# A change to a kernel

A Trainium2 kernel in raw Bass. Each change is traced through the code before it is run; then its result is given, and at the end why.

## The inputs

From the reference program:

~~~python
kernel_name = 'mk_sandwich_d2_jaxref_r4_96a8b0'
~~~

The reference program's inputs, by name, type and shape:

~~~text
L0_attn_x: float32 [2, 2048, 256]
L0_attn_w_attn: float32 [768, 256]
L0_attn_w_proj: float32 [256, 256]
L0_ffn_gate_w: float32 [8, 256]
L0_ffn_w1: float32 [8, 256, 704]
L0_ffn_w2: float32 [8, 704, 256]
L0_ffn_w3: float32 [8, 256, 704]
L0_ffn_sw1: float32 [256, 384]
L0_ffn_sw2: float32 [384, 256]
L0_ffn_sw3: float32 [256, 384]
L1_attn_Wq: float32 [256, 256]
L1_attn_Wk: float32 [256, 256]
L1_attn_Wv: float32 [256, 256]
L1_attn_Wo: float32 [256, 256]
L1_attn_G1: float32 [256, 16]
L1_attn_G2: float32 [16, 256]
L1_attn_gamma: float32 [256]
L1_attn_beta: float32 [256]
L1_attn_theta: float32 [16, 1, 16]
L1_ffn_wf: float32 [256, 256]
L1_ffn_uf: float32 [256, 256]
L1_ffn_bf: float32 [256]
L1_ffn_wi: float32 [256, 256]
L1_ffn_ui: float32 [256, 256]
L1_ffn_bi: float32 [256]
L1_ffn_wc: float32 [256, 256]
L1_ffn_uc: float32 [256, 256]
L1_ffn_bc: float32 [256]
L1_ffn_wo: float32 [256, 256]
L1_ffn_uo: float32 [256, 256]
L1_ffn_bo: float32 [256]
L1_ffn_in_c: float32 [256]
~~~

## The kernel

This version passes the check below. Parts that the changes do not touch are left out, as marked.

~~~python
from contextlib import ExitStack, contextmanager
import numpy as np
import concourse.bass as bass
from concourse import mybir
P = 128
F32 = mybir.dt.float32
F16 = mybir.dt.float16
I32 = mybir.dt.int32
ALU = mybir.AluOpType
ACT = mybir.ActivationFunctionType
AX_X = mybir.AxisListType.X
LANES = (0, 1)
# ... lines 13 to 18 stand in the diff
        def sb(name, shape, dt=F32):
            return stack.enter_context(nc.sbuf_tensor(f"{phase}_{name}", list(shape), dt))
        def ps(name, shape):
            return stack.enter_context(nc.psum_tensor(f"{phase}_{name}", list(shape), F32))
        yield sb, ps
def bc(ap, dim, n):
    return ap.unsqueeze(dim).broadcast_to([*ap.shape[:dim], n, *ap.shape[dim:]])
def chunks(ap, k):
    return ap.rearrange("p (k n) -> p k n", k=k)
def kcn(a):
    return a.rearrange("(k p) n -> p k n", p=P)
def semaphores(nc, phase, names):
    return {n: nc.alloc_semaphore(f"{phase}_{n}") for n in names.split()}
# ... lines 32 to 36 left out
def rows(dr, i):
    return dr[i * P:(i + 1) * P, :]
# ... lines 39 to 46 left out
def ln_rstd(e, S, tag, i, ln, half):
    e.wait_ge(S[f"mv{tag}"], i + 1)
    e.tensor_scalar(ln.ve[:], ln.mv[:, 1:2], LN_EPS, None, ALU.add).then_inc(S[f"ve{tag}"], 1)
    e.wait_ge(S[f"ve{tag}"], i + 1)
    if i >= 2:
        e.wait_ge(S[f"ln{tag}"], i - 1)
    e.tensor_tensor(ln.rstd[:], ln.ve[:], half, ALU.pow).then_inc(S[f"rs{tag}"], 1)
# ... lines 54 to 60 stand in the diff
        "ident": np.eye(P),
        "half": np.full((P, 1), -0.5),
        "head_of_16": (p % 64 // 16)[:, None] == np.arange(4),
        "before": p[:, None] < p[None, :],
        "ones": np.ones((P, P)),
        "rank": np.tile(experts - np.arange(experts), (P, 1)),
        "goes_on": np.tile(t > 0, (P, 1)),
        "one_e": np.ones((P, experts)),
        "slot": np.tile(np.arange(slots), (P, 1)),
        "token": p[:, None] + P * np.arange(nt)[None, :] - T // 2,
        "causal": p[:, None] <= p[None, :],
        "row": np.tile(p, (P, 1)),
    }
class Loads:
    def __init__(self, nc, name, pairs):
        self.pairs, self.sem = pairs, nc.alloc_semaphore(name)
    def start(self, e):
        for dst, src in self.pairs:
            e.dma_start(dst, src).then_inc(self.sem, 16)
    def wait(self, e):
        e.wait_ge(self.sem, 16 * len(self.pairs))
def build(nc, A, dram):
    T, C = A["x"].shape
    KC = C // P
# ... lines 85 to 91 stand in the diff
    tables = dram("tables", [T // 2, 2 * C], F32)
    with ExitStack() as keep:
        def sb(name, shape, dt=F32):
            return keep.enter_context(nc.sbuf_tensor(name, list(shape), dt))
        lay = const_layout(T, C, HEADS, E, SLOTS)
        consts = sb("consts", [P, sum(v.shape[1] for v in lay.values())])
        K, at = {}, 0
        for n, v in lay.items():
            K[n] = consts[:, at:at + v.shape[1]]
# ... lines 101 to 113 stand in the diff
            assert E * KC == pieces and E * KF % pieces == 0
            def w13_piece(t):
                n, dst = F // P * P, w13[:, t // KC, t % KC, :]
                first, second = (rows(A["w13"], t + (t // KC + part) * KC) for part in range(2))
                return (dst[:, 0:F], first), (dst[:, F:2 * F - n], second[:, n:F]), (dst[:, 2 * F - n:2 * F], second[:, 0:n])
            def w2_piece(w2, t):
                n = E * KF // pieces
                return (w2[:, t * n:(t + 1) * n, :],
                        A["w2"][t * n * P:(t + 1) * n * P, :].rearrange("(k p) n -> p k n", p=P))
# ... lines 123 to 139 stand in the diff
    RX, RO = 8, 4
    F = A["sw1"].shape[1]
    KF = F // P
    R = 2 * P
# ... lines 144 to 148 left out
    ident, gate = K["ident"], Sw["gateT"]
    outs = " ".join(f"out{r}" for r in range(RO))
    S = semaphores(nc, "wa", f"xa0 xa1 {outs} xno0 xno1 xts0 xts1 w13 set vb_set mv1 rs1 ap1 xnTp xnT k q v k1 km kmg"
                             " qT vb S mx sub exp pTp pTa pTb pv rec yn yTp yT z st2 mv2 ve2 rs2 ln2 xo mv3 rs3 ap3"
                             " x1p x1T lgp lg")
    V = semaphores(nc, "sr", "xt0 xt1 xt2 ha hb hc ga gb gT y yo yst0 yst1 w2"
                             " v e0 e1 x0 x1 pt zero eq hot token rows mm src idx")
    lead = [nc.alloc_semaphore(f"lead{L}") for L in LANES]
    with memory(nc, "wa") as (sb, ps):
# ... lines 158 to 172 left out
        bS, bP, bY = ps("S", [P, KC, 512]), ps("P", [P, 2, 512]), ps("Y", [P, 512])
        bxk, bqv, bZ = ps("xk", [P, 512]), ps("qv", [P, 512]), ps("Z", [P, 512])
    w2 = keep.enter_context(nc.sbuf_tensor("w2", [P, E * (A["w2"].shape[0] // E // P), C], F32))
    slots = [{"xa": keep.enter_context(nc.sbuf_tensor(f"slot_xa{L}", [P, C], F32)),
              "idx": keep.enter_context(nc.sbuf_tensor(f"slot_idx{L}", [P, 1], I32))} for L in LANES]
    bA, bB, bC, bR, pfx, ptot, psrc = bqv, bxk, bS[:, 0], bS[:, 1], bP[:, 0], bP[:, 1], bY
    with memory(nc, "sr") as (sb, ps):
        sw1, sw3, sw2 = (Sw[n] for n in ("sw1", "sw3", "sw2"))
        XT = [Sw[f"xt{r}"] for r in range(3)]
        GT, YO = ([Sw[f"{n}{L}"] for L in LANES] for n in ("g", "yo"))
        m1, m2, top = sb("m1", [P, NT]), sb("m2", [P, NT]), sb("top", [P, NT])
        eq, ex = sb("eq", [P, NT, E]), sb("ex", [P, NT, E])
        pick = [sb("pick0", [P, NT, E]), sb("pick1", [P, NT, E])]
        rest, rs, dm = sb("rest", [P, NT, E]), sb("rs", [P, NT]), sb("dm", [P, NT])
# ... lines 187 to 200 stand in the diff
    for sem in cleared:
        nc.release_semaphore(sem)
    la_tensor, la_vector, la_scalar, la_gpsimd, la_sync, Z = then_attention(X)
    S3 = bS[:].rearrange("p r (h k) -> p (r h) k", k=WIN)
    Y = bY[:, 0:HEADS * (D + 1)]
# ... lines 206 to 216 left out
    def load_tokens(e, g):
# ... lines 218 to 221 left out
        e.dma_start(XT[g % 3][:], kcn(xn1T)[:, :, row0(g):row0(g) + R]).then_inc(V[f"xt{g % 3}"], 16)
    def store_shared(e, g):
        e.wait_ge(V["yo"], g + 1)
        e.dma_start(ysh[row0(g):row0(g) + R, :].rearrange("(q p) c -> p q c", p=P),
                    YO[g % 2][:]).then_inc(V[f"yst{g % 2}"], 16)
    def sync(e):
        for s in range(STEPS):
            for i in tile(s, 0, NT):
# ... lines 230 to 233 left out
                e.dma_start(XA[i % RX][:], rows(A["x"], i)).then_inc(S[f"xa{i % 2}"], 16)
                if i >= 2 and i % 2 == 0 or i == NT - 1:
                    for dst, src in w13_piece((i - 1) // 2):
                        e.dma_start(dst, src).then_inc(S["w13"], 16)
# ... lines 238 to 241 left out
            for i in tile(s, 7, NT):
                e.wait_ge(S["ap3"], i + 1)
                e.dma_start(rows(xn1, i), B[i % 2]["xn1"][:]).then_inc(S[f"xno{i % 2}"], 16)
            for i in tile(s, 8, NT):
                e.wait_ge(S["x1T"], i + 1)
                e.dma_start(kcn(xn1T)[:, :, i * P:(i + 1) * P], B[i % 2]["x1T"][:]).then_inc(S[f"xts{i % 2}"], 16)
            for i in tile(s, 5, NT):
                e.wait_ge(S["xo"], i + 1)
                e.dma_start(rows(x1, i), XO[i % RO][:]).then_inc(S[f"out{i % RO}"], 16)
# ... lines 251 to 256 left out
        e.wait_ge(S["w13"], 48 * (NT // 2))
# ... lines 258 to 263 left out
        for q in range(EARLY, NG + 2):
            for p in range((q - EARLY) * 2, min((q - EARLY + 1) * 2, PIECES)):
                e.dma_start(*w2_piece(w2, p)).then_inc(V["w2"], 16)
            for g in tile(q, -3, NG):
                load_tokens(e, g)
            for g in tile(q, 2, NG):
                store_shared(e, g)
# ... lines 271 to 279 stand in the diff
            o = e.matmul(out, w[:, k, f * P:(f + 1) * P], XT[g % 3][:, k, :], start=(k == 0), stop=(k == KC - 1))
        return o
    def units(e, g):
        e.wait_ge(V[f"xt{g % 3}"], 16 * (g // 3 + 1))
# ... lines 284 to 290 left out
        if g >= 1:
            e.wait_ge(V["gT"], g)
# ... lines 293 to 296 left out
        up(e, sw3, 2, g, bB[:, R:2 * R]).then_inc(V["hb"], 1)
# ... lines 298 to 302 left out
    def result(e, g):
        e.wait_ge(V["gT"], g + 1)
        if g >= 1:
            e.wait_ge(V["yo"], g)
# ... lines 307 to 319 left out
    def tensor(e):
        first.wait(e)
        for s in range(STEPS):
# ... lines 323 to 337 left out
            for i in tile(s, 4, NT):
# ... lines 339 to 344 left out
                for b in range(NB):
                    at = pair_at(b)
# ... lines 347 to 431 left out
        for q in range(EARLY, NG + 1):
# ... lines 433 to 444 left out
            if q == 3:
                others.wait(e)
                e.wait_ge(V["v"], 15)
                e.matmul(pfx[:, 0:E * NT], K["before"], flat, start=True, stop=True)
                e.matmul(ptot[:, 0:E * NT], K["ones"], flat, start=True, stop=True).then_inc(V["pt"], 1)
# ... lines 450 to 458 stand in the diff
        def then(o):
            nonlocal n
            n += 1
            o.then_inc(V["v"], 1)
            e.wait_ge(V["v"], n)
# ... lines 464 to 466 left out
            then(e.tensor_tensor(eq[:], eq[:], bc(K["rank"], 1, NT), ALU.mult))
# ... lines 468 to 473 left out
        def weigh():
            e.tensor_tensor(ex[:], logits[:], bc(m1[:], 2, E), ALU.subtract).then_inc(V["x0"], 1)
# ... lines 476 to 478 left out
            e.tensor_tensor(dm[:], m2[:], m1[:], ALU.subtract).then_inc(V["x1"], 1)
            e.wait_ge(V["e1"], 1)
            then(e.tensor_tensor(weight[:, 1, :], dm[:], weight[:, 0, :], ALU.mult))
            then(e.tensor_tensor(mask[:], pick[0][:].rearrange("p t e -> p e t"),
                                 pick[1][:].rearrange("p t e -> p e t"), ALU.add))
        def count():
            e.wait_ge(V["pt"], 1)
# ... lines 486 to 500 stand in the diff
                then(e.tensor_reduce(top[:], eq[:], AX_X, ALU.add))
                then(e.tensor_copy(place[:, k, :], top[:]))
                then(e.tensor_scalar(pi[:], place[:, k, :], P - 1, None, ALU.bitwise_and))
                then(e.tensor_copy(row[:, k, :], pi[:]))
# ... lines 505 to 513 stand in the diff
            e.wait_ge(V["ga"], g + 1)
            e.wait_ge(V["gb"], g + 1)
            e.wait_ge(V["hc"], g + 1)
            gt = GT[g % 2]
            e.tensor_tensor(gt[:, 2], gt[:, 2], bB[:, R:2 * R], ALU.mult)
            e.tensor_tensor(gt[:, 0:2], gt[:, 0:2], chunks(bC[:], 2), ALU.mult).then_inc(V["gT"], 1)
        def one_hot_groups(groups):
            for m in groups:
# ... lines 522 to 524 left out
                e.tensor_tensor(d["eq"][:], bc(K["slot"], 1, Q), bc(slot[:, k, t:t + Q], 2, SLOTS),
                                ALU.is_equal).then_inc(V["eq"], 1)
# ... lines 527 to 530 left out
                e.tensor_tensor(d["r"][:], bc(K["row"], 1, Q), bc(row[:, k, t:t + Q], 2, P),
                                ALU.is_equal).then_inc(V["rows"], 1)
        e.memset(B[0]["vb"][:], 0.0).then_inc(S["set"], 1)
        for s in range(STEPS):
            if s == 2:
                first.wait(e)
# ... lines 537 to 616 left out
    def scalar(e):
# ... lines 618 to 633 left out
        for s in range(STEPS):
# ... lines 635 to 678 left out
            for i in tile(s, 3, NT):
# ... lines 680 to 682 left out
                e.copy(B[i % 2]["pT"][:, 0:4, :], chunks(bP[:, 0], 4)).then_inc(S["pTa"], 1)
            for i in tile(s, 4, NT):
# ... lines 685 to 687 left out
                e.copy(B[i % 2]["yT"][:], chunks(bZ[:, 0:C], KC)).then_inc(S["yT"], 1)
# ... lines 689 to 694 left out
        for q in range(EARLY, NG + 1):
            for g in tile(q, 0, NG):
                silu(g)
            if q == NG:
                e.wait_ge(V["src"], 1)
                e.wait_ge(S["w13"], 48 * (NT // 2))
# ... lines 701 to 703 left out
            if q == 2:
                e.wait_ge(V["x0"], 1)
                e.activation(ex[:], ex[:], ACT.Exp).then_inc(V["e0"], 1)
                e.wait_ge(V["x1"], 1)
                e.activation(dm[:], dm[:], ACT.Exp).then_inc(V["e1"], 1)
# ... lines 709 to 717 stand in the diff
        first.wait(e)
        for s in range(STEPS):
            for i in tile(s, 5, NT):
                ln_rstd(e, S, 2, i, B[i % 2]["ln2"], K["half"])
            for i in tile(s, 2, NT):
# ... lines 723 to 726 left out
                e.tensor_tensor(d["km"][:, 1], bc(d["k1"][:], 1, HC), bc(K["head_of_16"], 2, P),
                                ALU.mult).then_inc(S["kmg"], 1)
            for i in tile(s, 5, NT):
# ... lines 730 to 733 left out
                e.tensor_tensor(XO[i % RO][:], B[i % 2]["zn"][:], XA[i % RX][:], ALU.add).then_inc(S["xo"], 1)
# ... lines 735 to 739 left out
        for m in range(G):
            d = hot[m % 2]
            e.wait_ge(V["eq"], m + 1)
# ... lines 743 to 745 left out
            e.tensor_tensor(d["s"][:], d["eq"][:], bc(token[:], 2, SLOTS), ALU.mult).then_inc(V["hot"], 1)
            if m % 2:
                e.wait_ge(V["hot"], m + 1)
                e.tensor_scalar(token[:], token[:], float(Q * P), None, ALU.add).then_inc(V["token"], 1)
# ... lines 750 to 752 left out
        for i in LANES:
            e.tensor_copy(slots[i]["idx"][:], source[:, i:i + 1]).then_inc(V["idx"], 1)
            e.wait_ge(V["idx"], i + 1)
            e.indirect_dma_start(slots[i]["xa"][:], None, xn1,
                                 bass.IndirectOffsetOnAxis(ap=slots[i]["idx"][:, 0:1], axis=0)).then_inc(lead[i], 16)
        ex_gpsimd(e, 2, 4)
        for n in ("h1", "si1", "g1"):
            e.wait_ge(X[n], 1)
        e.wait_ge(X["wb"], 2)
# ... lines 762 to 768 stand in the diff
        block.scalar(scalar)
        block.vector(vector)
        block.gpsimd(gpsimd)
        block.tensor(tensor)
    finish(nc, {f"ex_{n}": v for n, v in X.items()} | {f"la_{n}": v for n, v in Z.items()})
def shared_space(W, space, A, C, KC):
    KF, EW, R, lane = A["sw1"].shape[1] // P, A["gateT"].shape[1], 2 * P, space.shape[1] // 2
    for at, names in ((0, (("gateT", KC, EW), ("xt1", KC, R), ("xt2", KC, R), ("g0", KF, R))),
# ... lines 777 to 780 left out
        assert at <= 2 * lane
TWO_PI = 2 * np.pi
TURN_HI = 6.28125
TURN_MID = float(np.float32(round((TWO_PI - TURN_HI) * 2 ** 21) / 2 ** 21))
# ... lines 785 to 811 stand in the diff
                e.wait_ge(S["idx"], i - 1)
                e.indirect_dma_start(d["xa"][:], None, xn1,
                                     bass.IndirectOffsetOnAxis(ap=d["idx"][:, 0:1], axis=0)).then_inc(S[f"xa{i % 2}"], 16)
        def sync(e, i0, i1):
# ... lines 816 to 822 stand in the diff
                e.wait_ge(S["cst"], 16 * TURNS)
        def fetch(e, i, k, done):
            if i >= 2:
                e.wait_ge(S["h1"], i - 1)
            if i == 1:
                e.wait_ge(V["yo"], NG)
                for L in LANES:
                    e.wait_ge(V[f"yst{L}"], 16 * (NG // 2))
            x = e.value_load(expert[0:1, i:i + 1], min_val=0, max_val=E - 1)
            dst, src = lane_w[:, i % 2, k:k + 1], w13[:, bass.ds(x, 1), k, :]
            (e.tensor_copy(dst, src) if k else e.copy(dst, src)).then_inc(S[done], 1)
        def up(e, i, at, out):
# ... lines 835 to 843 stand in the diff
                            e.wait_ge(S["wa"], i + 1)
                            e.wait_ge(S["wb"], i + 1)
                        if i >= 1:
                            e.wait_ge(S[f"g{half}"], i)
# ... lines 848 to 853 left out
                        o.then_inc(S[f"h{half}"], 1)
                    if half == 0:
                        for i in tile(s, 1, SLOTS):
                            d = B[i % 2]
                            e.wait_ge(S[f"xa{i % 2}"], 16 * (i // 2 + 1))
                            if i >= 1:
                                e.wait_ge(S["xT"], i)
# ... lines 861 to 863 left out
                        for i in tile(s, 3, SLOTS):
                            gT = B[i % 2]["gT"]
                            y = e.value_load(expert[0:1, i:i + 1], min_val=0, max_val=E - 1)
                            e.wait_ge(S["g1"], i + 1)
                            if i >= 1:
                                e.wait_ge(S["yo"], i)
# ... lines 870 to 873 left out
        def copies(e, s):
            for i in tile(s, 1, SLOTS):
# ... lines 876 to 878 left out
                e.copy(B[i % 2]["xT"][:], chunks(xb[:, 0:C], KC)).then_inc(S["xT"], 1)
                fetch(e, i, 0, "wa")
            for i in tile(s, 3, SLOTS):
# ... lines 882 to 884 left out
                e.copy(B[i % 2]["yo"][:], yb[:, 0:C]).then_inc(S["yo"], 1)
        def scalar(e, s0, s1):
            if s0 == 0:
                later.wait(e)
            elif s0 == 2:
                e.wait_ge(S["pos"], 1)
            for s in range(s0, STEPS if s1 is None else s1):
                for i in tile(s, 2, SLOTS):
                    d = B[i % 2]
                    for half, (c0, c1) in enumerate(PART):
                        n = (c1 - c0) * P
                        e.wait_ge(S[f"h{half}"], i + 1)
                        if i >= 2:
                            e.wait_ge(S["y"], i - 1)
                        o = e.activation(d["gT"][:, c0:c1], chunks(hb[2 * half][:, 0:n], c1 - c0), ACT.Silu)
                        if half:
                            o = e.activation(d["gT"][64:P, FULL], hb[2][0:64, n:n + P], ACT.Silu)
# ... lines 902 to 907 stand in the diff
                    e.wait_ge(S["red"], u + 1)
                    if u >= 1:
                        e.wait_ge(S["cst"], 16 * u)
                    e.activation(cs[:], red[:], ACT.Sin).then_inc(S["cs"], 1)
# ... lines 912 to 918 stand in the diff
                    for x, quarter in enumerate((0.25, 0.0)):
                        o = e.activation(trn[:, x], ang[:], ACT.Copy, scale=float(1 / TWO_PI), bias=quarter)
                    o.then_inc(S["trnq"], 1)
        def less(e, part, src, done):
            e.scalar_tensor_tensor(red[:], trn[:], -part, src, ALU.mult, ALU.add).then_inc(S[done], 1)
        def vector(e):
            e.tensor_scalar(pos[:], K["token"][:, 0:TURNS], float(T // 2), None, ALU.add).then_inc(S["pos"], 1)
            for s in range(STEPS):
                for i in tile(s, 1, SLOTS):
                    fetch(e, i, 1, "wb")
                for i in tile(s, 2, SLOTS):
                    d = B[i % 2]
                    for half, (c0, c1) in enumerate(PART):
                        n = (c1 - c0) * P
                        g = d["gT"][:, c0:c1]
                        e.wait_ge(S[f"si{half}"], i + 1)
                        o = e.tensor_tensor(g, g, chunks(hb[2 * half + 1][:, 0:n], c1 - c0), ALU.mult)
# ... lines 936 to 941 stand in the diff
                    e.wait_ge(S["trn"], u + 1)
                    if u >= 1:
                        e.wait_ge(S["cs"], u)
                    less(e, TURN_HI, bc(ang[:], 1, 2), "hi")
                for u in turn(s, 5):
                    e.wait_ge(S["hi"], u + 1)
# ... lines 948 to 953 stand in the diff
                    e.wait_ge(S["ahead"], u + 1)
                    e.tensor_scalar(red[:], red[:], PI_BELOW, -PI_BELOW, ALU.min, ALU.max).then_inc(S["red"], 1)
# ... lines 956 to 967 stand in the diff
    W |= {"bias": sb("bias", [P, 3, KC]), "c_start": sb("c_start", [P, KC]), "bo": sb("bo_row", [P, C])}
    return W, ([(W[n][:], kcn(A[n])) for n in names]
               + [(W["bias"][:, g, :], A[n]) for g, n in enumerate(("bf", "bi", "bc"))]
               + [(W["c_start"][:], A["in_c"]), (W["bo"][:], A["bo"].partition_broadcast(P))])
# ... lines 972 to 981 left out
def norm_scale(e, S, tag, i, ln, half, columns):
    n = columns * i
    e.wait_ge(S[f"mv{tag}"], 2 * i + 2)
    e.tensor_scalar(ln.ve[:], ln.mv[:, 1:2], LN_EPS, None, ALU.add).then_inc(S[f"rs{tag}"], 1)
# ... lines 986 to 988 left out
    e.tensor_tensor(ln.rs[:], ln.ve[:], half, ALU.pow).then_inc(S[f"rs{tag}"], 1)
    if columns == 3:
        e.wait_ge(S[f"rs{tag}"], n + 2)
        e.tensor_scalar(ln.nm[:], ln.mv[:, 0:1], ln.rs[:, 0:1], -1.0, ALU.mult, ALU.mult).then_inc(S[f"rs{tag}"], 1)
# ... lines 993 to 999 stand in the diff
    NT = T // P
    PAIRS = NT // 2
    G = ("f", "i", "c")
    ident = K["ident"]
# ... lines 1004 to 1007 left out
    S = semaphores(nc, "la", f"{dma} {ln} zero g1p g1T g12p g12 uc0 b0 bias y0 y1 x2 xnTp xnT qkp qks vgp v th gt qr kr"
                             " tq tk qT kT en em0 em1 em2 em3 O oT U st z y ga xo wTp wT gfi nfi fi gc nc ig fc cc uo"
                             " ucb o hb h ho hc hl fx0 fx1 fx2 fx3 fst0 fst1 fh1 fh3 fs fg fy fo")
    with memory(nc, "la") as (sb, ps):
        early = []
        def first(name, shape):
            early.append(int(np.prod(shape[1:])))
            return sb(name, shape)
        wqk, wvg, wo, g1, g2, gamma, beta = (W[n] for n in ("wqk", "wvg", "wo", "g1", "g2", "gamma", "beta"))
        sw1, sw3, sw2 = (Sw[n] for n in ("sw1", "sw3", "sw2"))
# ... lines 1018 to 1046 left out
        gates = Loads(nc, "l_gates", pairs)
        c0, bo = w["c_start"], w["bo"]
        bG, bH, bE = ps("G", [P, 512]), ps("H", [P, 512]), ps("E", [P, 4, 512])
        bX, bO = ps("X", [P, 512]), ps("O", [P, 512])
        STEPS = NT + 14
        def at(i):
# ... lines 1053 to 1058 left out
            return (bE[:, 0], bE[:, 3], bE[:, 2, 0:C]) if j < 6 and j % 2 else (bG[:], bH[:], bO[:, C:2 * C])
        def pair(s, lag):
            t = s - lag
            return (t // 2,) if t >= 0 and t % 2 == 0 and t // 2 < PAIRS else ()
# ... lines 1063 to 1073 stand in the diff
            r0 = at(NT - LATE + j)
            e.dma_start(FX[j % 4][:], kcn(xn1T)[:, :, r0:r0 + P]).then_inc(S[f"fx{j % 4}"], 16)
        def sync(e, ahead):
            if ahead:
# ... lines 1078 to 1081 left out
            for s in range(STEPS):
# ... lines 1083 to 1086 left out
                for i in tile(s, 0, NT):
# ... lines 1088 to 1093 left out
                    e.dma_start(d["ys"][:], rows2(ysh, i)).then_inc(S[f"ys{L}"], 16)
                    if i >= 2:
                        e.wait_ge(S["x2"], i - 1)
                    e.dma_start(d["xa"][:], rows2(x1, i)).then_inc(S[f"xa{L}"], 16)
                if s == 4:
                    gates.start(e)
                for j in late(s - 1):
                    e.wait_ge(S["fo"], j + 1)
                    e.dma_start(rows2(ysh, NT - LATE + j), FO[j % 2][:]).then_inc(S[f"fst{j % 2}"], 16)
                for u in pair(s, 2):
                    if u >= 2:
                        e.wait_ge(S["kr"], 2 * u - 2)
                    e.dma_start(CS[u % 2][:].rearrange("p x c -> p (x c)"), rows(tables, u)).then_inc(S[f"cs{u % 2}"], 16)
# ... lines 1107 to 1202 left out
        def late_units(e, j):
# ... lines 1204 to 1206 left out
            for w_up, bank, done in zip((sw1, sw3), late_banks(j), ("fh1", "fh3")):
                for f in range(SK):
                    for k in range(KC):
                        o = e.matmul(bank[:, f * P:(f + 1) * P], w_up[:, k, f * P:(f + 1) * P], FX[j % 4][:, k, :],
                                     start=(k == 0), stop=(k == KC - 1))
# ... lines 1212 to 1217 stand in the diff
            for k in range(KC):
                o = e.transpose(bX[:, k * P:(k + 1) * P], g1[:, k, :], ident)
            o.then_inc(S["g1p"], 1)
            e.wait_ge(X["yo"], SLOTS)
# ... lines 1222 to 1497 left out
                    e.scalar_tensor_tensor(d["yb"][:], d["yn"][:], n.rs[:], beta[:], ALU.mult,
                                           ALU.add).then_inc(S["ap1"], 1)
# ... lines 1500 to 1516 left out
        def gate_functions(e, t):
# ... lines 1518 to 1521 left out
            for g in range(2):
                for m in range(KC):
                    o = e.activation(d["fi"][:, g * KC + m], bG[:, (g * KC + m) * P:(g * KC + m + 1) * P], ACT.Tanh,
                                     scale=0.5, bias=bs[:, step, g, m:m + 1])
# ... lines 1526 to 1677 left out
        def gpsimd(e):
            half = K["half"]
# ... lines 1680 to 1685 left out
            for s in range(STEPS):
# ... lines 1687 to 1691 left out
                for i in tile(s, 2, NT):
# ... lines 1693 to 1698 left out
                    e.tensor_tensor(X2[i % 8][:], d["zm"][:], d["xa"][:], ALU.add).then_inc(S["x2"], 1)
# ... lines 1700 to 1723 left out
                for u in pair(s, 12):
                    p = H[u % 2]
                    e.wait_ge(S["mvh"], 2 * u + 2)
                    e.tensor_scalar(p["hve"][:], p["hmv"][:, :, 1], LN_EPS, None, ALU.add).then_inc(S["rsh"], 1)
                    e.wait_ge(S["rsh"], 2 * u + 1)
                    if u >= 2:
                        e.wait_ge(S["aph"], u - 1)
                    e.tensor_tensor(p["hrs"][:], p["hve"][:], half.broadcast_to([P, 2]), ALU.pow).then_inc(S["rsh"], 1)
# ... lines 1732 to 1738 stand in the diff
        return np.asarray(given[name])
    def t(name):
        return np.ascontiguousarray(g(name).T)
    def padded(a, shape):
# ... lines 1743 to 1759 left out
def kernel(**given):
# ... lines 1761 to 1763 left out
    arrays, A = {}, {}
    for name, a in inputs(given).items():
        arrays[f"in_{name}"] = a
        A[name] = nc.dram_tensor(f"in_{name}", a.shape, mybir.dt.from_np(a.dtype), kind="ExternalInput").ap()
    shape = given["L0_attn_x"].shape
    A["out"] = nc.dram_tensor("out", [shape[0] * shape[1], shape[2]], F32, kind="ExternalOutput").ap()
    def dram(name, shape, dt):
        return nc.dram_tensor(name, list(shape), dt, kind="Internal").ap()
# ... lines 1772 to 1774 left out
~~~

## The check

Each version is built for the chip and then run in the instruction-level simulator with its race detector on. The run must end, and the outputs must be finite and agree with the reference within bounds. A version can fail by a data race, a semaphore race, a deadlock, NaN or inf, wrong values, a read of memory that it has not written, or a refusal by the build. The simulator fills memory that was never written with NaN and refuses most reads of bytes that still belong to an earlier tile. The race detector takes semaphore waits and drains, with what follows from them, as order. Queue order serves between TensorE's matmuls and transposes, except in the row-tile case below; on another engine it does not order a compute instruction's write after an earlier compute instruction's read, whatever the distance. It also counts as data races, when nothing orders them, two engines on one PSUM bank and 32-partition quadrant, reads included; two matmuls from different row tiles of one tiling mode into one bank and quadrant; and two Pool instructions in which different Q7 cores both read or both write the same 16 partitions, the cores being counted from each operand's start partition. A wait on an engine's compute instruction covers its earlier compute instructions. Most reads of SBUF or PSUM bytes last written under another tensor's name are refused, padding included.

## Change 1, to the kernel above

~~~diff
--- before.py
+++ after.py
@@ -13,6 +13,7 @@
 LN_EPS = 1e-5
 HEADS, WIN = 16, 64
 LATE = 12
+BLOCK = 32
 @contextmanager
 def memory(nc, phase):
     with ExitStack() as stack:
@@ -54,7 +55,7 @@
 def ln_apply(e, S, tag, i, ln, src, out):
     e.wait_ge(S[f"rs{tag}"], i + 1)
     e.tensor_scalar(out, src, ln.mv[:, 0:1], ln.rstd[:, 0:1], ALU.subtract, ALU.mult).then_inc(S[f"ln{tag}"], 1)
-def const_layout(T=4096, C=256, heads=16, experts=8, slots=71):
+def const_layout(T=4096, C=256, heads=16, experts=8, slots=66):
     p, nt = np.arange(P), T // P
     e, t = np.divmod(np.arange(experts * nt), nt)
     return {
@@ -85,7 +86,10 @@
     NT = T // P
     E, F = A["w13"].shape[0] // (2 * C), A["w13"].shape[1]
     KF = -(-F // P)
-    SLOTS = (2 * T + E * (P - 1)) // P
+    SPLIT = P // BLOCK
+    MIXED = -(-E * (SPLIT - 1) // SPLIT)
+    WHOLE = -(-((2 * T + E * (BLOCK - 1)) // BLOCK - E * (SPLIT - 1)) // SPLIT)
+    SLOTS = WHOLE + MIXED
     x1, xn1, ysh = dram("x1", [T, C], F32), dram("xn1", [T, C], F32), dram("ysh", [T, C], F32)
     xn1T = dram("xn1T", [C, T], F32)
     yg = dram("yg", [SLOTS * P, C], F32)
@@ -101,13 +105,17 @@
             at += v.shape[1]
         logits, weight = sb("logits", [P, NT, E]), sb("weight", [P, 2, NT])
         place, source = sb("place", [P, 2, NT], I32), sb("source", [P, SLOTS], I32)
-        expert = sb("expert", [P, SLOTS], I32)
-        W, attention_pairs = attention_weights(sb, A, C, KC)
-        Sw = {n: sb(f"se_{n}", [P, A[n].shape[0] // P, A[n].shape[1]]) for n in ("sw1", "sw3", "sw2")}
+        expert = sb("expert", [P, WHOLE + MIXED * SPLIT], I32)
+        stage = sb("stage", [P, SPLIT, 3 * C])
+        Sw = stage_views(stage, A, (("sw1", "sw1"), ("sw3", "sw3"), ("sw2", "sw2"), ("wo", "Wo"), ("g1", "G1")))
+        W, attention_pairs, again_pairs = attention_weights(sb, A, C, KC)
+        W |= {n: Sw.pop(n) for n in ("wo", "g1")}
+        again_pairs += [(d[n][:], kcn(A[a])) for d, n, a in ((Sw, "sw1", "sw1"), (Sw, "sw3", "sw3"), (Sw, "sw2", "sw2"),
+                                                             (W, "wo", "Wo"), (W, "g1", "G1"))]
         n = sum(lay[k].shape[1] for k in ("ident", "half", "head_of_16"))
         first = Loads(nc, "l_consts", [(consts[:, 0:n], A["consts"][:, 0:n])])
         others = Loads(nc, "l_more", [(consts[:, n:], A["consts"][:, n:])])
-        later = Loads(nc, "l_attention", attention_pairs)
+        later, wide = Loads(nc, "l_attention", attention_pairs), Loads(nc, "l_wide", again_pairs)
         pieces = NT // 2
         with ExitStack() as moe:
             w13 = moe.enter_context(nc.sbuf_tensor("w13", [P, E, KC, 2 * F], F32))
@@ -123,17 +131,19 @@
             lane_w = moe.enter_context(nc.sbuf_tensor("lane_w", [P, 2, KC, 2 * F], F32))
             shared_space(Sw, lane_w[:].rearrange("p l k f -> p (l k f)"), A, C, KC)
             shared = Loads(nc, "l_shared", [(Sw[n][:], kcn(A[n])) for n in ("sw1", "sw3", "sw2", "gateT")])
-            def then_experts(w2, slots, lead, hb, xb, yb, S, V):
-                return experts(nc, xn1, yg, w13, lane_w, w2, slots, lead, source, expert, W["theta"], tables, K, T, C, KC, E,
-                               SLOTS, F, later, hb, xb, yb, V)
+            def then_experts(w2, slots, lead, hb, xb, yb, mb, S, V):
+                return experts(nc, xn1, yg, w13, lane_w, w2, slots, lead, source, expert, W, stage, tables, K, T, C, KC,
+                               E, WHOLE, MIXED, F, later, wide, hb, xb, yb, mb, V)
             def then_attention(X):
                 return attention_recurrence(nc, A, W, Sw, xn1T, x1, ysh, yg, weight, place, tables, K, T, C, KC, E * KC * 2 * F,
-                                            SLOTS, later, X)
+                                            WHOLE, MIXED, later, wide, X)
             local_and_route(nc, A, moe, Sw, x1, xn1, xn1T, ysh, logits, weight, place, source, expert, K, T, C, KC, NT, E,
-                            SLOTS, first, others, shared, later, w13_piece, w2_piece, then_experts, then_attention)
-def local_and_route(nc, A, keep, Sw, x1, xn1, xn1T, ysh, logits, weight, place, source, expert, K, T, C, KC, NT, E, SLOTS,
-                    first, others, shared, later, w13_piece, w2_piece, then_experts, then_attention):
+                            WHOLE, MIXED, first, others, shared, later, w13_piece, w2_piece, then_experts, then_attention)
+def local_and_route(nc, A, keep, Sw, x1, xn1, xn1T, ysh, logits, weight, place, source, expert, K, T, C, KC, NT, E, WHOLE,
+                    MIXED, first, others, shared, later, w13_piece, w2_piece, then_experts, then_attention):
     assert T <= 4096
+    SPLIT = P // BLOCK
+    SLOTS = WHOLE + MIXED
     D = C // HEADS
     NB = HEADS // 2
     HC = 64 // D
@@ -187,14 +197,17 @@
         mask, inc, pos = sb("mask", [P, E, NT]), sb("inc", [P, E * NT]), sb("pos", [P, E, NT])
         tot = sb("tot", [P, E * NT])
         bi, blk, cum, first_row = sb("bi", [P, E], I32), sb("blk", [P, E]), sb("cum", [P, E]), sb("first", [P, E])
-        cmp, se = sb("cmp", [P, SLOTS, E]), sb("se", [P, SLOTS])
+        ends, own_slots, rest_blk = sb("ends", [P, E + 1]), sb("own_slots", [P, E]), sb("rest_blk", [P, E])
+        rest_cum, jump = sb("rest_cum", [P, E]), sb("jump", [P, E])
+        past = eq[:].rearrange("p t e -> p (t e)").rearrange("p (e t) -> p e t", e=E)
+        cmp, se = sb("cmp", [P, WHOLE, E]), sb("se", [P, WHOLE])
         pi, row, slot = sb("pi", [P, NT], I32), sb("row", [P, 2, NT]), sb("slot", [P, 2, NT])
         hot = [{"r": sb(f"r_is{L}", [P, Q, P], F16), "eq": sb(f"slot_is{L}", [P, Q, SLOTS], F16),
                 "s": sb(f"s_is{L}", [P, Q, SLOTS], F16)} for L in LANES]
         token = sb("token", [P, Q])
         flat = mask[:].rearrange("p e t -> p (e t)")
     ex_tensor, ex_vector, ex_scalar, ex_gpsimd, ex_sync, X = then_experts(
-        w2, slots, lead, [bP[:, 0], bP[:, 1], bqv, bxk], bZ, bY, S, V)
+        w2, slots, lead, [bP[:, 0], bP[:, 1], bqv, bxk], bZ, bY, [bS[:, 0], bS[:, 1]], S, V)
     keep.close()
     S |= {"first": first.sem, "keys": keys.sem, "own": own.sem, "others": others.sem, "shared": shared.sem}
     cleared = [*S.values(), *V.values()]
@@ -271,9 +284,9 @@
         e.wait_ge(V["w2"], 16 * PIECES)
         for L in LANES:
             e.wait_ge(V[f"yst{L}"], 16 * (NG // 2))
-        ex_sync(e, 0, SLOTS - 2)
+        ex_sync(e, 0, WHOLE - 2)
         la_sync(e, True)
-        ex_sync(e, SLOTS - 2, None)
+        ex_sync(e, WHOLE - 2, None)
         la_sync(e, False)
     def up(e, w, f, g, out):
         for k in range(KC):
@@ -450,9 +463,9 @@
             for n in hot_groups(q)[1]:
                 sources(e, n)
         e.wait_ge(V["w2"], 16 * PIECES)
-        ex_tensor(e, 2, SLOTS + 2)
+        ex_tensor(e, 2, WHOLE + 2)
         la_tensor(e, True)
-        ex_tensor(e, SLOTS + 2, None)
+        ex_tensor(e, WHOLE + 2, None)
         la_tensor(e, False)
     def vector(e):
         n = 0
@@ -486,15 +499,30 @@
             then(e.tensor_copy(tot[:], ptot[:, 0:E * NT]))
             then(e.tensor_tensor_scan(inc[:], K["goes_on"], tot[:], 0.0, ALU.mult, ALU.add))
             last = inc[:].rearrange("p (e t) -> p e t", e=E)[:, :, NT - 1]
-            then(e.tensor_scalar(bi[:], last, float(P - 1), None, ALU.add))
-            then(e.tensor_scalar(bi[:], bi[:], 7, None, ALU.logical_shift_right))
+            then(e.tensor_scalar(bi[:], last, float(BLOCK - 1), None, ALU.add))
+            then(e.tensor_scalar(bi[:], bi[:], BLOCK.bit_length() - 1, None, ALU.logical_shift_right))
             then(e.tensor_copy(blk[:], bi[:]))
-            then(e.tensor_tensor_scan(cum[:], K["one_e"], blk[:], 0.0, ALU.mult, ALU.add))
-            then(e.tensor_tensor(first_row[:], cum[:], blk[:], ALU.subtract))
-            then(e.tensor_scalar(first_row[:], first_row[:], float(P), None, ALU.mult))
+            then(e.tensor_scalar(bi[:], bi[:], SPLIT.bit_length() - 1, None, ALU.logical_shift_right))
+            then(e.tensor_copy(first_row[:], bi[:]))
+            then(e.tensor_tensor_scan(cum[:], K["one_e"], first_row[:], 0.0, ALU.mult, ALU.add))
+            then(e.memset(ends[:, 0:1], 0.0))
+            then(e.tensor_scalar(ends[:, 1:E + 1], cum[:], float(WHOLE), None, ALU.min))
+            then(e.tensor_tensor(own_slots[:], ends[:, 1:E + 1], ends[:, 0:E], ALU.subtract))
+            then(e.scalar_tensor_tensor(rest_blk[:], own_slots[:], -float(SPLIT), blk[:], ALU.mult, ALU.add))
+            then(e.tensor_tensor_scan(rest_cum[:], K["one_e"], rest_blk[:], 0.0, ALU.mult, ALU.add))
+            then(e.tensor_scalar(first_row[:], ends[:, 0:E], float(P), None, ALU.mult))
+            then(e.tensor_scalar(own_slots[:], own_slots[:], float(P), None, ALU.mult))
+            then(e.tensor_tensor(jump[:], rest_cum[:], rest_blk[:], ALU.subtract))
+            then(e.tensor_scalar(jump[:], jump[:], float(BLOCK), float(WHOLE * P), ALU.mult, ALU.add))
+            then(e.tensor_tensor(jump[:], jump[:], own_slots[:], ALU.subtract))
+            then(e.tensor_tensor(jump[:], jump[:], first_row[:], ALU.subtract))
             then(e.tensor_tensor(inc[:], inc[:], tot[:], ALU.subtract))
             then(e.tensor_tensor(inc[:], inc[:], pfx[:, 0:E * NT], ALU.add))
-            then(e.tensor_tensor(pos[:], inc[:].rearrange("p (e t) -> p e t", e=E), bc(first_row[:], 2, NT), ALU.add))
+            rank = inc[:].rearrange("p (e t) -> p e t", e=E)
+            then(e.tensor_tensor(past, rank, bc(own_slots[:], 2, NT), ALU.is_ge))
+            then(e.tensor_tensor(past, past, bc(jump[:], 2, NT), ALU.mult))
+            then(e.tensor_tensor(pos[:], rank, bc(first_row[:], 2, NT), ALU.add))
+            then(e.tensor_tensor(pos[:], pos[:], past, ALU.add))
         def places():
             for k in range(2):
                 then(e.tensor_tensor(eq[:], pick[k][:], pos[:].rearrange("p e t -> p t e"), ALU.mult))
@@ -505,9 +533,10 @@
                 then(e.tensor_scalar(pi[:], place[:, k, :], 7, None, ALU.logical_shift_right))
                 then(e.tensor_copy(slot[:, k, :], pi[:]))
         def owners():
-            then(e.tensor_tensor(cmp[:], bc(cum[:], 1, SLOTS), bc(K["slot"], 2, E), ALU.is_le))
-            then(e.tensor_reduce(se[:], cmp[:], AX_X, ALU.add))
-            then(e.tensor_scalar(expert[:], se[:], float(E - 1), None, ALU.min))
+            for ends_e, at, n in ((ends[:, 1:E + 1], 0, WHOLE), (rest_cum[:], WHOLE, MIXED * SPLIT)):
+                then(e.tensor_tensor(cmp[:, 0:n], bc(ends_e, 1, n), bc(K["slot"][:, 0:n], 2, E), ALU.is_le))
+                then(e.tensor_reduce(se[:, 0:n], cmp[:, 0:n], AX_X, ALU.add))
+                then(e.tensor_scalar(expert[:, at:at + n], se[:, 0:n], float(E - 1), None, ALU.min))
             then(e.tensor_copy(token[:], K["token"][:, 0:Q]))
             e.memset(hot[0]["r"][:], 0.0).then_inc(V["zero"], 1)
         def gated(g):
@@ -709,9 +738,9 @@
         e.wait_ge(V["yo"], NG)
         for L in LANES:
             e.wait_ge(V[f"yst{L}"], 16 * (NG // 2))
-        ex_scalar(e, 2, SLOTS + 2)
+        ex_scalar(e, 2, WHOLE + 2)
         la_scalar(e, True)
-        ex_scalar(e, SLOTS + 2, None)
+        ex_scalar(e, WHOLE + 2, None)
         la_scalar(e, False)
     def gpsimd(e):
         e.memset(B[1]["vb"][:], 0.0).then_inc(S["set"], 1)
@@ -762,7 +791,7 @@
         e.wait_ge(X["yst0"], 16)
         for sem in cleared:
             e.sem_clear(sem)
-        ex_gpsimd(e, 4, SLOTS)
+        ex_gpsimd(e, 4, WHOLE)
         la_gpsimd(e)
     with nc.Block() as block:
         block.sync(sync)
@@ -785,27 +814,57 @@
 TURN_LO = float(TWO_PI - TURN_HI - TURN_MID)
 TO_INT = 1.5 * 2 ** 23
 PI_BELOW = float(np.nextafter(np.float32(np.pi), np.float32(0)))
-def experts(nc, xn1, yg, w13, lane_w, w2, slots, lead, source, expert, theta, tables, K, T, C, KC, E, SLOTS, F, later, hb, xb,
-            yb, V):
+def stage_views(stage, A, names):
+    flat, at, views = stage[:].rearrange("p j n -> p (j n)"), 0, {}
+    for name, a in names:
+        k, n = A[a].shape[0] // P, A[a].shape[1]
+        views[name] = chunks(flat[:, at:at + k * n], k)
+        at += k * n
+    assert at <= flat.shape[1]
+    return views
+def mixed_space(W, C, KC, KF, F):
+    a, b = (W[n][:].rearrange("p k n -> p (k n)") for n in ("wqk", "wvg"))
+    return {"g": a[:, 0:F], "yo": a[:, 0:C], "xT": chunks(a[:, F:F + KC * P], KC),
+            "gT": chunks(b[:, 0:KF * P], KF), "xa": b[:, KF * P:KF * P + C]}
+def experts(nc, xn1, yg, w13, lane_w, w2, slots, lead, source, expert, W, stage, tables, K, T, C, KC, E, SLOTS, MIXED, F, later,
+            wide, hb, xb, yb, mb, V):
     KF = -(-F // P)
     FULL = F // P
     assert F % P == 64
     S = semaphores(nc, "ex", "idx xTp xT h0 h1 si0 si1 g0 g1 y yo yst0 yst1 wa wb"
-                             " pos ang trnq trn hi mid lo ahead red cs cst")
+                             " pos ang trnq trn hi mid lo ahead red cs cst"
+                             " mpad midx mxa mxTp mxT mst mread mh0 mh1 msi0 msi1 mg0 mg1 mgTp mgTa mgTb my myo myst")
     S |= {f"xa{L}": lead[L] for L in LANES}
     NG = 2 * ((T // 2 - LATE // 2 * P) // (2 * P))
     with memory(nc, "ex") as (sb, _):
         B = [slots[L] | {n: sb(f"{n}{L}", s) for n, s in (
             ("xT", [P, KC, P]), ("gT", [P, KF, P]), ("yo", [P, C]))} for L in LANES]
+        SPLIT = P // BLOCK
+        M = mixed_space(W, C, KC, KF, F)
+        M["idx"] = sb("midx", [P, 1], I32)
         STEPS = SLOTS + 3
         PART = ((0, 3), (3, FULL))
         TURNS = T // 2 // P
         pos, ang = sb("pos", [P, TURNS]), sb("ang", [P, C])
         trn, red, cs = (sb(n, [P, 2, C]) for n in ("trn", "red", "cs"))
         def turn(s, first):
-            return ((s - first) // 4,) if s >= first and (s - first) % 4 == 0 and (s - first) // 4 < TURNS else ()
+            return ((s - first) // 3,) if s >= first and (s - first) % 3 == 0 and (s - first) // 3 < TURNS else ()
+        HU, TAIL, KH = F // 2, F - FULL * P, KF // 2
+        FILLS = (1, 2, 3, 4, 6, 7)
+        def mixed(s, part):
+            m = (s - 8 - part) // 8
+            return (m,) if s >= 8 + part and (s - part) % 8 == 0 and m < MIXED else ()
+        def fill_of(s):
+            return [(m, n) for n, part in enumerate(FILLS) for m in mixed(s, part)]
         def gpsimd(e, i0, i1):
             for i in range(i0, i1):
+                for m in mixed(i, 0):
+                    if m >= 1:
+                        e.wait_ge(S["mxTp"], m)
+                    e.tensor_copy(M["idx"][:], source[:, SLOTS + m:SLOTS + m + 1]).then_inc(S["midx"], 1)
+                    e.wait_ge(S["midx"], m + 1)
+                    e.indirect_dma_start(M["xa"], None, xn1,
+                                         bass.IndirectOffsetOnAxis(ap=M["idx"][:, 0:1], axis=0)).then_inc(S["mxa"], 16)
                 d = B[i % 2]
                 e.wait_ge(S["xTp"], i - 1)
                 e.tensor_copy(d["idx"][:], source[:, i:i + 1]).then_inc(S["idx"], 1)
@@ -816,7 +875,13 @@
             for i in range(i0, SLOTS if i1 is None else i1):
                 e.wait_ge(S["yo"], i + 1)
                 e.dma_start(rows(yg, i), B[i % 2]["yo"][:]).then_inc(S[f"yst{i % 2}"], 16)
-                for u in turn(i, 8):
+                for m in mixed(i, 5):
+                    e.wait_ge(S["myo"], m + 1)
+                    e.dma_start(rows(yg, SLOTS + m), M["yo"]).then_inc(S["myst"], 16)
+                if i == SLOTS - 6:
+                    e.wait_ge(S["myst"], 16 * MIXED)
+                    wide.start(e)
+                for u in turn(i, 5):
                     e.wait_ge(S["cs"], u + 1)
                     e.dma_start(rows(tables, u), cs[:].rearrange("p x c -> p (x c)")).then_inc(S["cst"], 16)
             if i1 is None:
@@ -835,9 +900,105 @@
             for k in range(KC):
                 o = e.matmul(out, lane_w[:, i % 2, k, at:at + P], B[i % 2]["xT"][:, k, :], start=(k == 0), stop=(k == KC - 1))
             return o
+        def block(j):
+            return slice(BLOCK * j, BLOCK * j + BLOCK)
+        def fill(e, s):
+            for m, n in fill_of(s):
+                if n % 2:
+                    e.wait_ge(S["mread"], 3 * m + n // 2 + 1)
+                elif m or n:
+                    e.wait_ge(S[("my", "mh0", "mh1")[n // 2]], m + (n > 0))
+                for j in range(SPLIT):
+                    at = SLOTS + SPLIT * m + j
+                    x = e.value_load(expert[0:1, at:at + 1], min_val=0, max_val=E - 1)
+                    if n < 4:
+                        k, a, b = n % 2, n // 2 * HU, HU + n // 2 * (HU + TAIL)
+                        e.tensor_copy(stage[:, j:j + 1, 0:b - a], w13[:, bass.ds(x, 1), k, a:b])
+                        c = F + TAIL + n // 2 * HU
+                        d = F + TAIL + HU if n < 2 else 2 * F
+                        o = e.tensor_copy(stage[:, j:j + 1, b - a:b - a + d - c], w13[:, bass.ds(x, 1), k, c:d])
+                    else:
+                        o = e.tensor_copy(stage[:, j, 0:KH * C].rearrange("p (k n) -> p k n", k=KH),
+                                          w2[:, bass.ds(KF * x + (n - 4) * KH, KH), :])
+                o.then_inc(S["mst"], 1)
+        def mixed_up(e, k, at, n, out):
+            for j in range(SPLIT):
+                o = e.matmul(out[block(j), 0:n], M["xT"][:, k, block(j)], stage[:, j, at:at + n],
+                             start=(k == 0), stop=(k == KC - 1))
+            return o
+        def mixed_products(e, s):
+            for m in mixed(s, 0):
+                e.wait_ge(S["mxa"], 16 * m + 16)
+                if m >= 1:
+                    e.wait_ge(S["myo"], m)
+                for k in range(KC):
+                    o = e.transpose(mb[1][:, k * P:(k + 1) * P], M["xa"][:, k * P:(k + 1) * P], K["ident"])
+                o.then_inc(S["mxTp"], 1)
+            for m, n in fill_of(s):
+                e.wait_ge(S["mst"], len(FILLS) * m + n + 1)
+                if n == 0:
+                    e.wait_ge(S["mxT"], m + 1)
+                if n == 2:
+                    e.wait_ge(S["mg0"], m + 1)
+                if n < 4:
+                    first = HU + n // 2 * TAIL
+                    mixed_up(e, n % 2, 0, first, mb[0])
+                    o = mixed_up(e, n % 2, first, 2 * HU - first, mb[1])
+                else:
+                    if n == 4:
+                        e.wait_ge(S["mgTa"], m + 1)
+                        e.wait_ge(S["mgTb"], m + 1)
+                    for k in range(KH):
+                        c = (n - 4) * KH + k
+                        for j in range(SPLIT):
+                            o = e.matmul(mb[0][block(j), 0:C], M["gT"][:, c, block(j)], stage[:, j, k * C:(k + 1) * C],
+                                         start=(c == 0), stop=(c == KF - 1))
+                o.then_inc(S[("mread", "mh0", "mread", "mh1", "mread", "my")[n]], 1)
+            for m in mixed(s, 5):
+                e.wait_ge(S["mg1"], m + 1)
+                for c in range(FULL):
+                    e.transpose(mb[c // 4][:, c % 4 * P:(c % 4 + 1) * P], M["g"][:, c * P:(c + 1) * P], K["ident"])
+                e.transpose(mb[1][0:64, P:2 * P], M["g"][:, FULL * P:F], K["ident"]).then_inc(S["mgTp"], 1)
+        def mixed_copies(e, s):
+            for m in mixed(s, 0):
+                e.wait_ge(S["mxTp"], m + 1)
+                e.copy(M["xT"], chunks(mb[1][:, 0:C], KC)).then_inc(S["mxT"], 1)
+            for m in mixed(s, 2):
+                e.wait_ge(S["mh0"], m + 1)
+                if m >= 1:
+                    e.wait_ge(S["myst"], 16 * m)
+                e.activation(M["g"][:, 0:HU], mb[0][:, 0:HU], ACT.Silu).then_inc(S["msi0"], 1)
+            for m in mixed(s, 4):
+                e.wait_ge(S["mh1"], m + 1)
+                e.activation(M["g"][:, HU:F], mb[0][:, 0:HU], ACT.Silu).then_inc(S["msi1"], 1)
+            for m in mixed(s, 5):
+                e.wait_ge(S["mgTp"], m + 1)
+                e.copy(M["gT"][:, 0:4], chunks(mb[0], 4)).then_inc(S["mgTa"], 1)
+            for m in mixed(s, 7):
+                e.wait_ge(S["my"], m + 1)
+                e.copy(M["yo"], mb[0][:, 0:C]).then_inc(S["myo"], 1)
+        def mixed_gates(e, s):
+            for m in mixed(s, 2):
+                e.wait_ge(S["msi0"], m + 1)
+                g = M["g"][:, 0:HU]
+                e.tensor_tensor(g, g, mb[1][:, 0:HU], ALU.mult).then_inc(S["mg0"], 1)
+            for m in mixed(s, 4):
+                e.wait_ge(S["msi1"], m + 1)
+                g, tail = M["g"][:, HU:FULL * P], M["g"][:, FULL * P:F]
+                e.tensor_tensor(g, g, mb[1][:, 0:FULL * P - HU], ALU.mult)
+                e.tensor_tensor(tail, tail, mb[0][:, HU:HU + TAIL], ALU.mult).then_inc(S["mg1"], 1)
+            for m in mixed(s, 5):
+                e.wait_ge(S["mgTp"], m + 1)
+                if m == 0:
+                    e.memset(M["gT"][64:P, FULL], 0.0).then_inc(S["mpad"], 1)
+                    e.wait_ge(S["mpad"], 1)
+                e.tensor_copy(M["gT"][:, 4:FULL], chunks(mb[1][:, 0:(FULL - 4) * P], FULL - 4))
+                e.tensor_copy(M["gT"][0:64, FULL], mb[1][0:64, P:2 * P]).then_inc(S["mgTb"], 1)
         def tensor(e, s0, s1):
             for s in range(s0, STEPS if s1 is None else s1):
                 for half in range(2):
+                    if half:
+                        mixed_products(e, s)
                     for i in tile(s, 2, SLOTS):
                         if half == 0:
                             e.wait_ge(S["xT"], i + 1)
@@ -902,6 +1063,7 @@
                         o.then_inc(S[f"si{half}"], 1)
                         if half == 0:
                             copies(e, s)
+                            mixed_copies(e, s)
                 if s < 2 or s == STEPS - 1:
                     copies(e, s)
                 for u in turn(s, 7):
@@ -912,7 +1074,7 @@
                 for u in turn(s, 3):
                     if u >= 1:
                         e.wait_ge(S["hi"], u)
-                    e.activation(ang[:], theta[:], ACT.Copy, scale=pos[:, u:u + 1]).then_inc(S["ang"], 1)
+                    e.activation(ang[:], W["theta"][:], ACT.Copy, scale=pos[:, u:u + 1]).then_inc(S["ang"], 1)
                     e.wait_ge(S["ang"], u + 1)
                     if u >= 1:
                         e.wait_ge(S["lo"], u)
@@ -936,6 +1098,8 @@
                         if half:
                             o = e.tensor_tensor(d["gT"][0:64, FULL], d["gT"][64:P, FULL], hb[2][64:P, n:n + P], ALU.mult)
                         o.then_inc(S[f"g{half}"], 1)
+                        if half == 0:
+                            mixed_gates(e, s)
                 for u in turn(s, 4):
                     e.wait_ge(S["trnq"], u + 1)
                     e.tensor_scalar(trn[:], trn[:], TO_INT, TO_INT, ALU.add, ALU.subtract).then_inc(S["trn"], 1)
@@ -948,6 +1112,7 @@
                     less(e, TURN_MID, red[:], "mid")
                     e.wait_ge(S["mid"], u + 1)
                     less(e, TURN_LO, red[:], "lo")
+                fill(e, s + 1)
                 for u in turn(s, 6):
                     e.wait_ge(S["lo"], u + 1)
                     e.tensor_scalar(red[:, 0], red[:, 0], float(np.pi / 2), None, ALU.add).then_inc(S["ahead"], 1)
@@ -956,12 +1121,11 @@
         return tensor, vector, scalar, gpsimd, sync, S
 def attention_weights(sb, A, C, KC):
     W = {n: sb(f"la_{n}", s) for n, s in (
-        ("wqk", [P, KC, 2 * C]), ("wvg", [P, KC, 2 * C]), ("wo", [P, KC, C]),
-        ("g1", [P, KC, P]), ("g2", [P, C]),
+        ("wqk", [P, KC, 2 * C]), ("wvg", [P, KC, 2 * C]), ("g2", [P, C]),
         ("gamma", [P, C]), ("beta", [P, C]), ("theta", [P, C]))}
-    return W, ([(W[n][:], kcn(A[a])) for n, a in (("wqk", "Wqk"), ("wo", "Wo"), ("g1", "G1"))]
-               + [(W["wvg"][:, :, 0:C], kcn(A["Wv"])), (W["g2"][:], A["G2"])]
-               + [(W[n][:], A[n].partition_broadcast(P)) for n in ("gamma", "beta", "theta")])
+    return W, ([(W["g2"][:], A["G2"])]
+               + [(W[n][:], A[n].partition_broadcast(P)) for n in ("gamma", "beta", "theta")]), [
+        (W["wqk"][:], kcn(A["Wqk"])), (W["wvg"][:, :, 0:C], kcn(A["Wv"]))]
 def recurrence_weights(sb, A, C, KC):
     names = ("wf", "wi", "wc", "wo", "uf", "ui", "uc", "uo")
     W = {n: sb(n, [P, KC, C]) for n in names}
@@ -993,7 +1157,7 @@
 def norm_apply(e, S, tag, i, ln, src, dst):
     e.wait_ge(S[f"rs{tag}"], 3 * i + 3)
     e.activation(dst, src, ACT.Identity, scale=ln.rs[:, 0:1], bias=ln.nm[:, 0:1]).then_inc(S[f"ap{tag}"], 1)
-def attention_recurrence(nc, A, W, Sw, xn1T, x1, ysh, yg, weight, place, tables, K, T, C, KC, ROOM, SLOTS, later, X):
+def attention_recurrence(nc, A, W, Sw, xn1T, x1, ysh, yg, weight, place, tables, K, T, C, KC, ROOM, SLOTS, MIXED, later, wide, X):
     CH = 4
     HD = C // HEADS
     HALF = T // 2
@@ -1063,11 +1227,13 @@
         def matrices_read(e):
             e.wait_ge(X["wa"], SLOTS)
             e.wait_ge(X["wb"], SLOTS)
+            e.wait_ge(X["mst"], 6 * MIXED)
         def experts_end(e):
             e.wait_ge(X["y"], SLOTS)
             e.wait_ge(X["cst"], 16 * (HALF // P))
             for L in LANES:
                 e.wait_ge(X[f"yst{L}"], 16 * ((SLOTS + 1 - L) // 2))
+            e.wait_ge(X["myst"], 16 * MIXED)
         def late_rows(e, j):
             if j >= 4:
                 e.wait_ge(S["fh3"], j - 3)
@@ -1212,6 +1378,7 @@
                 o.then_inc(S[done], 1)
         def tensor(e, ahead):
             if ahead:
+                wide.wait(e)
                 late_units(e, 0)
                 return
             late_units(e, 1)
@@ -1732,7 +1899,7 @@
                 for u in pair(s, 13):
                     if s >= DRAIN and u < PAIRS - 1:
                         result(e, u)
-        S |= {"later": later.sem, "gates": gates.sem}
+        S |= {"later": later.sem, "wide": wide.sem, "gates": gates.sem}
         return tensor, vector, scalar, gpsimd, sync, S
 def inputs(given):
     def g(name):
~~~

### Trace

1. Hunks in order.
 - `BLOCK = 32`. `const_layout` slots goes 71→66. `SPLIT`, `MIXED`, `WHOLE` are new.
 - `expert` becomes [P, WHOLE+24]. `stage` [P,4,768] holds sw1, sw3, sw2, wo and g1. New load group `wide`.
 - Call signatures change.
 - Routing tiles `ends`, `own_slots`, `rest_blk`, `rest_cum`, `jump`. `past` is a view of `eq`; `cmp`/`se` shrink.
 - `mb` is banks `bS[:,0]`, `bS[:,1]`.
 - Step bounds become WHOLE. `count` and `owners` are rewritten.
 - `experts` gains a mixed-slot path with 19 semaphores, `fill`, `M` views of wqk/wvg, and `turn` with period 3.
 - `attention_weights` splits its loads. `matrices_read`, `experts_end` and la `tensor` gain waits.

2. Sizes. T=4096, E=8, C=256. The old 71 equals (8192+8·127)//128, which agrees. New: MIXED = ceil(24/4) = 6; (8192+248)//32 = 263; WHOLE = ceil(239/4) = 60; total 66, matching `slots=66`. Do the leftover blocks always fit in 24? If the floors sum below 60, each expert leaves at most 3, so 24. Otherwise at most 263−240 = 23. They fit.

3. Position arithmetic. `bi` is (n+31)>>5, copied to `blk`, then >>2 into `first_row`; scanned into `cum`, capped by `min` WHOLE into `ends`. `own_slots` is the difference and `rest_blk` = blk − 4·own. For rank ≥ own·128, pos = rank + first_row + jump = 7680 + 32·(earlier rest blocks) + rank − 128·own. That is right, and `place >> 7` and `& 127` still address it. Each operation passes through `then`, so read-after-write on VectorE is waited for. `past` overwrites `eq` before `places` rewrites it.

4. `owners`: does the loop variable `n` disturb the counter in `then`? It is local to `owners`, while `then` binds the `n` of `vector`. The tensor wait `V["v"], 15` precedes `count`, which itself waits on `pt`, so that number is unaffected. Other `V["v"]` waits, if any, stand in left-out lines.

5. `stage` space. With F=704, KF=6, HU=352, TAIL=64, KH=3: sw1, sw3 and sw2 take 768 each (three shared chunks, as `gt[:, 0:2]` and `gt[:, 2]` show), wo 512, g1 256; sum 3072 = 4·768. The assert holds exactly, and total SBUF barely moves.

6. First overwrite of `stage`. The first fill runs in VectorE loop s=8 (part 1 at s=9) with no wait of its own. Could shared-expert matmuls still be reading sw2? VectorE's `fetch` at i==1 already ran `e.wait_ge(V["yo"], NG)`, and `yo` follows those matmuls. Closed there.

7. Fill contents. w13 rows are w1 0:704, w3 tail 704:768, w3 head 768:1408. Half 0 copies 0:352 and 768:1120. Half 1 copies 352:768 (416 columns) and 1120:1408 (288). `mixed_up` takes `first` = 352, then 416, with the remainder 352, then 288, into `mb[1]`. All are at most 512 columns. The gate for HU:640 multiplies by 288 columns of `mb[1]`; the tail uses `mb[0][:, 352:416]`. Consistent.

8. Are the w2 copies by VectorE ordered after the w2 loads? Fill n=4 waits `mh1` ≥ m+1, and TensorE produced it after `e.wait_ge(V["w2"], 16 * PIECES)`. Closed transitively.

9. Fill handshakes, m=0: n=1 waits mread 1, n=2 mh0 1, n=3 mread 2, n=4 mh1 1, n=5 mread 3. m=3, n=0 waits my 3; n=5 waits mread 12. TensorE increments `mread` three times per m and waits mst 6m+n+1. Each fill for step s+1 needs only what TensorE finishes by step s. The last mixed step is 8+40+7 = 55, below 62, so no cycle appears.

10. PSUM accumulation. Blocks j write partitions 32j..32j+31, each starting its own quadrant. The Trainium skill's PSUM page makes the cleared region bank × written quadrants, so `start` on one block spares the others. All use K=128, so these are column tiles, not row tiles. Nothing else uses `mb` between n=0 and n=1; hb, xb, yb lie in other banks.

11. Reuse of `mb`.
 - Transposes at part 0 into `mb[1]` wait `myo`, m; n=0 waits `mxT`.
 - n=2 waits `mg0`, which follows the Silu read of `mb[0]`.
 - Part 5 transposes wait `mg1`, after both engines' reads; 4 chunks fill `mb[0]`, the rest take 256 columns of `mb[1]`.
 - n=4 waits `mgTa` and `mgTb`.
 - At part 5 ScalarE reads `mb[0]` and VectorE `mb[1]`, different banks.
 - Before s=8, shared uses of `bS` are closed because TensorE has waited `wa`, which follows `V["yo"]`.

12. `M` views. wqk flat: g 0:704, yo 0:256, xT 704:960. wvg flat: gT 0:768, xa 768:1024, exactly 1024. yo overlaps g: yo is written after `my`, well past the g transposes, and the next g[0:352] waits `myst`, 16·m. The second Silu writes 352:704, clear of yo. gT chunk 5's upper half is zeroed once with `mpad`; nothing overwrites it until `wide`.

13. Gather. `midx` is rewritten for m≥1 only after `mxTp` m, which implies the previous DMA landed. GpSimd covers i = 8, 16, …, 48. Unused rows gather whatever index `source` holds; its computation is left out.

14. `wide.start` runs at i=54. The last mixed store is issued at i=53, and `myst` 96 implies `my` and `myo` for m=5, hence all reads of stage, g, gT, xT and xa. The call range 0..57 includes 54. TensorE runs `wide.wait` after step 61, before `late_units(e, 0)`, which may reuse the `bS` banks; that wait orders the ScalarE and VectorE reads too.

15. wvg's second half is not in `wide`. Semaphores g12p/g12 suggest it is produced from g1 and g2, but those lines are left out; g1's transposes follow `wide.wait` on TensorE.

16. `turn` with period 3: 16 turns. Sync at i=5+3u ends at 50. ScalarE `cs` at 7+3u ends at 52; its `cst` 16u needs sync i=2+3u, reached after ScalarE step 5+3u. The new angle at 6+3u waits hi from 4+3u and lo from 5+3u. No cycle, and `red` stays guarded by `cs`.

17. Freeing. `matrices_read` adds mst 36, so w13 reads and the fills' w2 reads have ended; `experts_end` adds myst 96. GpSimd clears V after wb ≥ 2; the new code waits on no V semaphore. Semaphores grow by 20, and S and V are released before la allocates.

18. Weighing. No fault was found. The riskiest access is the reuse of `stage` and wqk/wvg as working space; `e.wait_ge(V["yo"], NG)` closes its start, and `e.wait_ge(S["myst"], 16 * MIXED)` with `wide.wait(e)` closes its end. Remaining doubt lies in left-out lines. The forecast is a pass.

Verdict before the run: it passes the check (chance of passing: 82 in 100).

### Result

The version passed the check. It also gave the right result on a Trainium2 chip.

## Why change 1 passed

A near version deadlocked:

~~~text
DeadlockException: Deadlock detected!
simulate(): machine quiescent with 8 timeline(s) still parked — deadlock:
  Core 0: ACT waits for SP, SP waits for ACT.
  Core 0: ACT is stuck at I-2368 (Activation, kernel.py:1073): ex_cst (Sem214) is 0 and must be >= 16. SP I-491 (DMACopy, kernel.py:886) would add 16, but comes 1 instruction after I-489, where SP is stuck; 15 more instructions would add to it.
  Core 0: SP is stuck at I-489 (DMACopy, kernel.py:877): ex_yo (Sem199) is 8 and must be >= 9. ACT I-2394 (TensorCopy, kernel.py:1046) would add 1, but comes 11 instructions after I-2368, where ACT is stuck; 51 more instructions would add to it.
[cut]
~~~

From that version to this one:

~~~diff
--- before.py
+++ after.py
@@ -882,5 +882,5 @@
                     e.wait_ge(S["myst"], 16 * MIXED)
                     wide.start(e)
-                for u in turn(i, 8):
+                for u in turn(i, 5):
                     e.wait_ge(S["cs"], u + 1)
                     e.dma_start(rows(tables, u), cs[:].rearrange("p x c -> p (x c)")).then_inc(S["cst"], 16)
~~~

The riskiest place is the shorter table cadence, period 3 instead of 4, because SP both stores expert rows and sends `cs` out.

SP reaches turn u at i=5+3u after `e.wait_ge(S["yo"], i + 1)`, which is yo 6+3u. ScalarE's `copies` make that at step 8+3u. The next `cs` write, at step 10+3u, waits cst 16(u+1). So the yo that SP needs comes two steps before the wait that depends on SP. `for u in turn(i, 5):` keeps this right.

The near version kept 8 there. Turn 0 was then sent at i=8, behind the store that needs yo 9, made at ScalarE step 11. Turn 1's `cs` is at step 10 and waits cst 16. Step 10's copy of slot 7 had brought yo to 8. That matches the message: ACT has `ex_cst` 0 and needs 16; SP has `ex_yo` 8 and needs 9; each one's producer stands behind the other's block.

At period 4, offset 8 was safe: turn 1 fell on step 11, whose `copies`, called earlier in that step, make yo 9. The rule comes from the code and the message: each queue issues in program order, so neither block can be passed.

The trace in hindsight. The forecast was right. Step 16 decided it: "needs sync i=2+3u, reached after ScalarE step 5+3u" recounts correctly, and turn u's `cs` stands at 7+3u. It did not single out offset 5 as what makes this hold, and step 18 named other accesses as the riskiest.

Step 17 is false as worded: "the new code waits on no V semaphore". The added lines of `count` and `owners` go through `then`, which runs `e.wait_ge(V["v"], n)`.

Steps 13 and 15 rest partly on left-out lines (`source`, the second half of wvg). The result settles these doubts for the check's inputs, and the one chip run gave right values.

To carry over. When a side task's period inside a pipelined loop is shortened, recompute its offset on every engine. The instruction that produces what the issuing queue waits for must come, in program order, before the instruction that waits on that queue.
